# A change to a kernel

A Trainium2 kernel in Tile for eight cores. Each change is traced through the code before it is run; then its result is given, and at the end why.

## The inputs

From the reference program:

~~~python
kernel_name = 'mk_xattn_ffn_d1_seqx_r4_1bff6b'
~~~

The reference program's inputs, by name, type and shape, before any split over the cores:

~~~text
x: bfloat16 [4, 512, 512]
ctx_2048: bfloat16 [4, 512, 512]
L0_xattn_Wq: bfloat16 [512, 512]
L0_xattn_Wk: bfloat16 [512, 512]
L0_xattn_Wv: bfloat16 [512, 512]
L0_ffn_Wr: bfloat16 [512, 7]
L0_ffn_br: bfloat16 [7]
L0_ffn_gate_bias: bfloat16 [7]
L0_ffn_Wup: bfloat16 [7, 512, 512]
L0_ffn_bup: bfloat16 [7, 512]
L0_ffn_Wgate: bfloat16 [7, 512, 512]
L0_ffn_bgate: bfloat16 [7, 512]
L0_ffn_Wdown: bfloat16 [7, 512, 512]
L0_ffn_bdown: bfloat16 [7, 512]
L0_ffn_Wsu: bfloat16 [512, 512]
L0_ffn_bsu: bfloat16 [512]
L0_ffn_Wsg: bfloat16 [512, 512]
L0_ffn_bsg: bfloat16 [512]
L0_ffn_Wsd: bfloat16 [512, 512]
L0_ffn_bsd: bfloat16 [512]
~~~

## The kernel

This version passes the check below. Lines that stand in the diff are not repeated here, as marked.

~~~python
import numpy as np
import concourse.bass as bass
import concourse.tile as tile
from concourse import mybir
BF = mybir.dt.bfloat16
F32 = mybir.dt.float32
I32 = mybir.dt.int32
AF = mybir.ActivationFunctionType
OP = mybir.AluOpType
AX = mybir.AxisListType
def input_shard_spec():
    return {
        "x": (("core_a", "core_b"), "hbm", None),
        "ctx_2048": (("core_a", "core_b"), None, None),
    }
def kernel(tc, ins, outs):
    nc = tc.nc
    P = 128
    NT = 2
# ... lines 20 to 47 stand in the diff
        nc.sync.dma_start_transpose(out=wq[0][:], in_=Wq[0:P, :])
        nc.sync.dma_start_transpose(out=wk[1][:], in_=Wk[256:512, :])
# ... lines 50 to 55 stand in the diff
            for k, (nm, snm) in enumerate((("L0_ffn_Wup", "L0_ffn_Wsu"), ("L0_ffn_Wgate", "L0_ffn_Wsg"), ("L0_ffn_Wdown", "L0_ffn_Wsd"))):
                t = wpool.tile([P, 4, 512], BF, name=f"w{k}_{e}")
                src = ins[snm][:, :] if e == 0 else ins[nm][e - 1]
                nc.sync.dma_start(out=t[:], in_=src.rearrange("(t p) i -> p t i", p=P))
                ts.append(t)
            wu.append(ts[0]); wg.append(ts[1]); wd.append(ts[2])
        wr = cpool.tile([P, 4, 7], BF, name="wr")
        nc.gpsimd.dma_start(out=wr[:], in_=ins["L0_ffn_Wr"].rearrange("(t p) e -> p t e", p=P))
        brow = cpool.tile([16, 512], BF, name="brow")
        nc.gpsimd.dma_start(out=brow[0:1, :], in_=ins["L0_ffn_bsu"][None, :])
        nc.gpsimd.dma_start(out=brow[1:8, :], in_=ins["L0_ffn_bup"][:, :])
# ... lines 67 to 74 stand in the diff
        beps = cpool.tile([P, 3], F32, name="beps")
        nc.vector.memset(beps[:, 0:1], 1e-6)
# ... lines 77 to 299 stand in the diff
            cc.wait_inc(recv, 16, acquire=[every[:]])
        nc.sync.dma_start(out=out.rearrange("b (r t p) d -> p (b r) t d", r=2, t=2, p=P), in_=every[:].rearrange("p r (t d) -> p r t d", t=2))
~~~

## The check

Each version is built for the chip and then run in the instruction-level simulator with its race detector on. The run must end, and the outputs must be finite and agree with the reference within bounds. A version can fail by a data race, a semaphore race, a deadlock, NaN or inf, wrong values, a read of memory that it has not written, or a refusal by the build. The simulator fills memory that was never written with NaN and refuses most reads of bytes that still belong to an earlier tile. Tile gives a tile its slot at its first write; tiles of one tag take their slots in the order in which the code first writes them, while other ready work may be reordered; a deadlock over slots is found when the kernel is built.

## Change 1, to the kernel above

~~~diff
--- before.py
+++ after.py
@@ -20,28 +20,35 @@
     out = outs[0]
     x_in = ins["x"][0]
     ctx_in = ins["ctx_2048"][0]
-    const_np = np.zeros((P, 138), np.float32)
+    const_np = np.zeros((P, 522), np.float32)
+    ar = np.arange(P)
     const_np[:, 0:P] = np.eye(P)
-    const_np[np.arange(P), P + np.arange(P) // 16] = 1.0
-    const_np[:, 136] = (np.arange(P) // 16) % 2 == 0
-    const_np[:, 137] = (np.arange(P) // 16) % 2 == 1
+    const_np[ar, P + ar // 16] = 1.0
+    const_np[:, 136] = (ar // 16) % 2 == 0
+    const_np[:, 137] = (ar // 16) % 2 == 1
+    const_np[:, 138:266] = ar[:, None] < ar[None, :]
+    const_np[:, 266:394] = 1.0
+    const_np[:, 394:522] = ar[None, :]
     const_d = nc.inline_tensor(const_np)
     import contextlib
-    with contextlib.ExitStack() as es:
+    es = contextlib.ExitStack()
+    with es:
+        es.enter_context(tc.manual_schedule())
         cpool = es.enter_context(tc.sbuf_pool(name="const", bufs=1))
         wpool = es.enter_context(tc.sbuf_pool(name="w", bufs=1))
         work = es.enter_context(tc.sbuf_pool(name="work", bufs=2))
-        psS = es.enter_context(tc.psum_pool(name="psS", bufs=1))
-        psP = es.enter_context(tc.psum_pool(name="psP", bufs=1))
         psM = es.enter_context(tc.psum_pool(name="psM", bufs=2))
-        nc.scalar.preload_act_table_set("natural_log_exp_and_others")
+        ea = es.enter_context(contextlib.ExitStack())
+        apool = ea.enter_context(tc.sbuf_pool(name="attn", bufs=1))
+        awork = ea.enter_context(tc.sbuf_pool(name="awork", bufs=2))
+        psS = ea.enter_context(tc.psum_pool(name="psS", bufs=1))
         xt = cpool.tile([P, NT, 512], BF, name="xt")
-        nc.scalar.dma_start(out=xt[:], in_=x_in.rearrange("(t p) d -> p t d", p=P))
-        cst = cpool.tile([P, 138], F32, name="cst")
+        nc.sync.dma_start(out=xt[:], in_=x_in.rearrange("(t p) d -> p t d", p=P))
+        cst = cpool.tile([P, 522], F32, name="cst")
         nc.gpsimd.dma_start(out=cst[:], in_=const_d[:, :])
-        wq = [cpool.tile([P, 4, P], BF, name="wq0"), cpool.tile([P, 4, 384], BF, name="wq1")]
-        wk = [cpool.tile([P, 4, 256], BF, name=f"wk{i}") for i in range(4)]
-        ctxT = cpool.tile([P, 4, 512], BF, name="ctxT")
+        wq = [apool.tile([P, 4, P], BF, name="wq0"), apool.tile([P, 4, 384], BF, name="wq1")]
+        wk = [apool.tile([P, 4, 256], BF, name=f"wk{i}") for i in range(4)]
+        ctxT = apool.tile([P, 4, 512], BF, name="ctxT")
         Wq, Wk, Wv = ins["L0_xattn_Wq"], ins["L0_xattn_Wk"], ins["L0_xattn_Wv"]
         nc.sync.dma_start_transpose(out=wk[0][:], in_=Wk[0:256, :])
         nc.sync.dma_start_transpose(out=ctxT[:], in_=ctx_in)
@@ -50,6 +57,7 @@
         nc.sync.dma_start_transpose(out=wq[1][:], in_=Wq[P:512, :])
         nc.sync.dma_start_transpose(out=wk[2][:], in_=Wv[0:256, :])
         nc.sync.dma_start_transpose(out=wk[3][:], in_=Wv[256:512, :])
+        nc.scalar.preload_act_table_set("natural_log_exp_and_others")
         wu, wg, wd = [], [], []
         for e in range(8):
             ts = []
@@ -67,8 +75,8 @@
         nc.gpsimd.dma_start(out=brow[8:9, :], in_=ins["L0_ffn_bsg"][None, :])
         nc.gpsimd.dma_start(out=brow[9:16, :], in_=ins["L0_ffn_bgate"][:, :])
         bd = cpool.tile([8, 512], BF, name="bd")
-        nc.gpsimd.dma_start(out=bd[0:1, :], in_=ins["L0_ffn_bsd"][None, :])
-        nc.gpsimd.dma_start(out=bd[1:8, :], in_=ins["L0_ffn_bdown"][:, :])
+        nc.gpsimd.dma_start(out=bd[7:8, :], in_=ins["L0_ffn_bsd"][None, :])
+        nc.gpsimd.dma_start(out=bd[0:7, :], in_=ins["L0_ffn_bdown"][:, :])
         gb = cpool.tile([P, 2, 7], BF, name="gb")
         nc.gpsimd.dma_start(out=gb[:, 0, :], in_=ins["L0_ffn_br"][None, :].to_broadcast([P, 7]))
         nc.gpsimd.dma_start(out=gb[:, 1, :], in_=ins["L0_ffn_gate_bias"][None, :].to_broadcast([P, 7]))
@@ -77,223 +85,389 @@
         nc.vector.memset(beps[:, 1:2], 1e-5)
         nc.vector.memset(beps[:, 2:3], -4.0)
         zer = cpool.tile([P, 512], BF, name="zer")
-        nc.gpsimd.memset(zer[:], 0.0)
+        nc.vector.memset(zer[:], 0.0)
         selw = cpool.tile([P, 184], BF, name="selw")
-        nc.gpsimd.memset(selw[:], 0.0)
+        nc.vector.memset(selw[:], 0.0)
+        Vp = apool.tile([P, 4, 32, 17], BF, name="Vp")
+        nc.gpsimd.memset(Vp[:, :, :, 16:17], 1.0)
+        pw = psM.tile([P, 512], F32, name="pw", tag="M")
+        for i in range(12):
+            nc.tensor.matmul(pw[:], zer[:, 0:P], zer[:], start=True, stop=True)
         ident = cpool.tile([P, P], BF, name="ident")
         nc.vector.tensor_copy(ident[:], cst[:, 0:P])
         nc.vector.tensor_copy(selw[:, 56:64], cst[:, P:P + 8])
         selT = cpool.tile([P, 8, P], BF, name="selT")
-        nc.gpsimd.tensor_copy(selT[:].rearrange("p c (g i) -> p (c g) i", i=16), cst[:, 0:64].unsqueeze(2).to_broadcast([P, 64, 16]))
+        def build_selT(c0, c1):
+            nc.vector.tensor_copy(selT[:, c0:c1, :].rearrange("p c (g i) -> p (c g) i", i=16), cst[:, 8 * c0:8 * c1].unsqueeze(2).to_broadcast([P, 8 * (c1 - c0), 16]))
         st = work.tile([P, NT, 6], F32, name="lnst")
         mv = work.tile([P, NT, 2], F32, name="lnmv")
         for t in range(NT):
             nc.vector.bn_stats(st[:, t, :], xt[:, t, :])
+        for t in range(NT):
             nc.vector.bn_aggr(mv[:, t, :], st[:, t, :])
         rs1 = work.tile([P, NT], F32, name="rs1")
         nc.scalar.activation(rs1[:], mv[:, :, 1], AF.Ln, bias=beps[:, 1:2])
         nc.scalar.activation(rs1[:], rs1[:], AF.Exp, scale=-0.5)
-        xnT = cpool.tile([P, 4, 256], BF, name="xnT")
+        build_selT(0, 1)
+        build_selT(4, 5)
+        xnT = apool.tile([P, 4, 256], BF, name="xnT")
         for t in range(NT):
-            xn = work.tile([P, 512], BF, name="xn", tag="xn")
+            xn = awork.tile([P, 512], BF, name="xn", tag="xn")
             nc.vector.tensor_scalar(xn[:], xt[:, t, :], mv[:, t, 0:1], rs1[:, t:t + 1], op0=OP.subtract, op1=OP.mult)
             pt = psM.tile([P, 4, P], BF, name="pt", tag="M")
             for k in range(4):
                 nc.tensor.transpose(pt[:, k, :], xn[:, k * P:(k + 1) * P], ident[:])
-            nc.vector.tensor_copy(xnT[:, :, t * P:(t + 1) * P], pt[:])
-        KT = [cpool.tile([P, 512], BF, name=f"KT{j}") for j in range(4)]
-        Qm = [cpool.tile([P, NT, 2, P], BF, name=f"Qm{j}") for j in range(4)]
-        Vp = cpool.tile([P, 4, 32, 17], BF, name="Vp")
-        nc.gpsimd.memset(Vp[:, :, :, 16:17], 1.0)
-        def qk_group(js, tag, act):
-            kr, qr = {}, {}
-            sqs = []
-            for j in js:
-                pk = psM.tile([P, 512], F32, name="pk", tag="M")
+            if t == 0:
+                nc.scalar.copy(xnT[:, :, t * P:(t + 1) * P], pt[:])
+            else:
+                nc.vector.tensor_copy(xnT[:, :, t * P:(t + 1) * P], pt[:])
+        KT = [apool.tile([P, 512], BF, name=f"KT{j}") for j in range(4)]
+        Qm = [apool.tile([P, NT, 2, P], BF, name=f"Qm{j}") for j in range(4)]
+        kr, qr, sk, sq = {}, {}, {}, {}
+        def k_raw(j, act=False):
+            pk = psM.tile([P, 512], F32, name="pk", tag="M")
+            for k in range(4):
+                nc.tensor.matmul(pk[:], wk[j][:, k, 0:256:2], ctxT[:, k, :], start=(k == 0), stop=(k == 3))
+            kr[j] = awork.tile([P, 512], BF, name="kr", tag="kr", bufs=3)
+            sk[j] = awork.tile([P, 512], BF, name="sk", tag="sk", bufs=2)
+            nc.vector.tensor_copy(kr[j][:], pk[:])
+            if act:
+                nc.scalar.activation(sk[j][:], pk[:], AF.Square)
+            else:
+                nc.vector.tensor_tensor(sk[j][:], kr[j][:], kr[j][:], op=OP.mult)
+        def q_raw(j, act=False):
+            pq = psM.tile([P, 256], F32, name="pq", tag="M")
+            for k in range(4):
+                lw = wq[0][:, k, :] if j == 0 else wq[1][:, k, (j - 1) * P:j * P]
+                nc.tensor.matmul(pq[:], lw, xnT[:, k, :], start=(k == 0), stop=(k == 3))
+            qr[j] = awork.tile([P, 256], BF, name="qr", tag="qr", bufs=3)
+            sq[j] = awork.tile([P, 256], BF, name="sq", tag="sq", bufs=2)
+            nc.vector.tensor_copy(qr[j][:], pq[:])
+            if act:
+                nc.scalar.activation(sq[j][:], pq[:], AF.Square)
+            else:
+                nc.vector.tensor_tensor(sq[j][:], qr[j][:], qr[j][:], op=OP.mult)
+        def rs_group(js):
+            pss = psM.tile([P, 512], F32, name="pss", tag="M")
+            for i, j in enumerate(js):
+                nc.tensor.matmul(pss[:], selw[:, 56 - 8 * j:184 - 8 * j], sk[j][:], start=(i == 0), stop=False)
+                nc.tensor.matmul(pss[:], selw[:, 24 - 8 * j:152 - 8 * j], sq[j][:].unsqueeze(1).to_broadcast([P, 2, 256]), start=False, stop=(i == len(js) - 1))
+            rs = awork.tile([P, 512], F32, name="rs", tag="rs", bufs=1)
+            nc.scalar.activation(rs[:], pss[:], AF.Ln, scale=1.0 / 16, bias=beps[:, 0:1])
+            rsb = awork.tile([P, 512], BF, name="rsb", tag="rsb")
+            nc.scalar.activation(rsb[:], rs[:], AF.Exp, scale=-0.5)
+            return rsb
+        def scale_kq(j, rsb):
+            pr2 = psM.tile([P, 256], F32, name="pr2", tag="M")
+            nc.tensor.matmul(pr2[:], selT[:, 4 + j, :], rsb[:, 0:256], start=True, stop=True)
+            pr = psM.tile([P, 512], F32, name="pr", tag="M")
+            nc.tensor.matmul(pr[:], selT[:, j, :], rsb[:], start=True, stop=True)
+            for par in range(2):
+                nc.vector.scalar_tensor_tensor(Qm[j][:, :, par, :], qr[j][:].rearrange("p (t q) -> p t q", t=2), cst[:, 136 + par:137 + par],
+                                               pr2[:].rearrange("p (t q) -> p t q", t=2), op0=OP.mult, op1=OP.mult)
+            nc.vector.tensor_tensor(KT[j][:], kr[j][:], pr[:], op=OP.mult)
+        def v_part(half, mt):
+            pvh = psM.tile([P, 256], F32, name="pvh", tag="M")
+            for q in range(2):
                 for k in range(4):
-                    nc.tensor.matmul(pk[:], wk[j][:, k, 0:256:2], ctxT[:, k, :], start=(k == 0), stop=(k == 3))
-                kr[j] = work.tile([P, 512], BF, name="kr", tag="kr", bufs=4)
-                nc.vector.tensor_copy(kr[j][:], pk[:])
-                sk = work.tile([P, 512], BF, name="sk", tag="sk", bufs=3)
-                if act:
-                    nc.scalar.activation(sk[:], pk[:], AF.Square)
-                else:
-                    nc.vector.tensor_tensor(sk[:], kr[j][:], kr[j][:], op=OP.mult)
-                pq = psM.tile([P, 256], F32, name="pq", tag="M")
-                for k in range(4):
-                    lw = wq[0][:, k, :] if j == 0 else wq[1][:, k, (j - 1) * P:j * P]
-                    nc.tensor.matmul(pq[:], lw, xnT[:, k, :], start=(k == 0), stop=(k == 3))
-                qr[j] = work.tile([P, 256], BF, name="qr", tag="qr", bufs=4)
-                nc.vector.tensor_copy(qr[j][:], pq[:])
-                sq = work.tile([P, 256], BF, name="sq", tag="sq", bufs=3)
-                if act:
-                    nc.scalar.activation(sq[:], pq[:], AF.Square)
-                else:
-                    nc.vector.tensor_tensor(sq[:], qr[j][:], qr[j][:], op=OP.mult)
-                sqs.append((j, sk, sq))
-            pss = psM.tile([P, 512], F32, name="pss", tag="M")
-            for i, (j, sk, sq) in enumerate(sqs):
-                nc.tensor.matmul(pss[:], selw[:, 56 - 8 * j:184 - 8 * j], sk[:], start=(i == 0), stop=False)
-                nc.tensor.matmul(pss[:], selw[:, 24 - 8 * j:152 - 8 * j], sq[:].unsqueeze(1).to_broadcast([P, 2, 256]), start=False, stop=(i == len(sqs) - 1))
-            rs = work.tile([P, 512], F32, name="rs", tag="rs")
-            nc.scalar.activation(rs[:], pss[:], AF.Ln, scale=1.0 / 16, bias=beps[:, 0:1])
-            rsb = work.tile([P, 512], BF, name="rsb", tag="rsb")
-            nc.scalar.activation(rsb[:], rs[:], AF.Exp, scale=-0.5)
-            for j in js:
-                pr = psM.tile([P, 512], F32, name="pr", tag="M")
-                nc.tensor.matmul(pr[:], selT[:, j, :], rsb[:], start=True, stop=True)
-                nc.vector.tensor_tensor(KT[j][:], kr[j][:], pr[:], op=OP.mult)
-                pr2 = psM.tile([P, 256], F32, name="pr2", tag="M")
-                nc.tensor.matmul(pr2[:], selT[:, 4 + j, :], rsb[:, 0:256], start=True, stop=True)
-                for par in range(2):
-                    nc.vector.scalar_tensor_tensor(Qm[j][:, :, par, :], qr[j][:].rearrange("p (t q) -> p t q", t=2), cst[:, 136 + par:137 + par],
-                                                   pr2[:].rearrange("p (t q) -> p t q", t=2), op0=OP.mult, op1=OP.mult)
-        def v_half(half):
-            for mt in range(4):
-                pvv_ = psM.tile([P, 256], F32, name="pvh", tag="M")
-                for q in range(2):
-                    for k in range(4):
-                        nc.tensor.matmul(pvv_[:, q * P:(q + 1) * P], ctxT[:, k, mt * P:(mt + 1) * P], wk[2 * half + q][:, k, 1:256:2], start=(k == 0), stop=(k == 3))
-                nc.vector.tensor_copy(Vp[:, mt, half * 16:half * 16 + 16, 0:16], pvv_[:].rearrange("p (h d) -> p h d", d=16))
+                    nc.tensor.matmul(pvh[:, q * P:(q + 1) * P], ctxT[:, k, mt * P:(mt + 1) * P], wk[2 * half + q][:, k, 1:256:2], start=(k == 0), stop=(k == 3))
+            nc.vector.tensor_copy(Vp[:, mt, half * 16:half * 16 + 16, 0:16], pvh[:].rearrange("p (h d) -> p h d", d=16))
         Sb = psS.tile([P, 4, 2, 256], F32, name="Sb")
         x2 = cpool.tile([P, NT, 512], F32, name="x2")
-        x2T = cpool.tile([P, 4, 256], BF, name="x2T")
-        pT = cpool.tile([8, NT, P], BF, name="pT")
-        prob = cpool.tile([P, NT, 8], F32, name="prob")
-        cnt = [0]
-        def attn_block(T, j, pv):
-            for mt in range(4):
-                b = cnt[0] % 2
-                cnt[0] += 1
-                for rg in range(4):
-                    nc.tensor.matmul(Sb[:, rg, b, :], KT[j][32 * rg:32 * rg + 32, mt * P:(mt + 1) * P],
-                                     Qm[j][32 * rg:32 * rg + 32, T, :, :], start=True, stop=True)
-                pp = work.tile([P, 4, 256], BF, name="pp", tag="pp", bufs=3)
-                nc.scalar.activation(pp[:], Sb[:, :, b, :], AF.Exp, scale=0.25, bias=beps[:, 2:3])
-                for rg in range(4):
-                    for par in range(2):
-                        h = 8 * j + 2 * rg + par
-                        nc.tensor.matmul(pv[:, h // 16, (h % 16) * 17:(h % 16) * 17 + 17], pp[:, rg, par * P:(par + 1) * P],
-                                         Vp[:, mt, h, :], start=False, stop=(mt == 3), skip_group_check=True)
-        def pv_tile():
-            pv = psP.tile([P, 2, 512], F32, name="pv", tag="pv")
-            for b in range(2):
-                nc.tensor.matmul(pv[:, b, 0:272], zer[:, 0:P], zer[:, 0:272], start=True, stop=False, skip_group_check=True)
-            return pv
-        def attn_post(T, pv):
-            pvv = pv[:, :, 0:272].rearrange("p b (h c) -> p b h c", c=17)
-            rz = work.tile([P, 2, 16], F32, name="rz", tag="rz")
-            nc.vector.reciprocal(rz[:], pvv[:, :, :, 16])
-            at = work.tile([P, 512], F32, name="at", tag="at", bufs=1)
-            for b in range(2):
-                nc.vector.tensor_tensor(at[:, b * 256:(b + 1) * 256].rearrange("p (h d) -> p h d", d=16), pvv[:, b, :, 0:16],
-                                        rz[:, b, :].unsqueeze(2).to_broadcast([P, 16, 16]), op=OP.mult)
-            nc.vector.tensor_tensor(x2[:, T, :], at[:], xt[:, T, :], op=OP.add)
-            st = work.tile([P, 6], F32, name="lnst2", tag="lnst2")
-            nc.vector.bn_stats(st[:], x2[:, T, :])
-            mv = work.tile([P, 2], F32, name="lnmv2", tag="lnmv2")
-            nc.vector.bn_aggr(mv[:], st[:])
-            rs = work.tile([P, 1], F32, name="rs2", tag="rs2")
-            nc.scalar.activation(rs[:], mv[:, 1:2], AF.Ln, bias=beps[:, 1:2])
-            nc.scalar.activation(rs[:], rs[:], AF.Exp, scale=-0.5)
+        x2T = [cpool.tile([P, 4, P], BF, name=f"x2T{t}") for t in range(NT)]
+        xh = [cpool.tile([P, 512], BF, name=f"xh{t}") for t in range(NT)]
+        order = [(0, 0), (1, 0), (0, 1), (1, 1), (0, 2), (0, 3), (1, 2), (1, 3)]
+        steps = [(T, j, mt) for (T, j) in order for mt in range(4)]
+        pps, exps, pvt = {}, {}, {}
+        def emit_S(i):
+            T, j, mt = steps[i]
+            for rg in range(4):
+                ins_ = nc.tensor.matmul(Sb[:, rg, i % 2, :], KT[j][32 * rg:32 * rg + 32, mt * P:(mt + 1) * P],
+                                        Qm[j][32 * rg:32 * rg + 32, T, :, :], start=True, stop=True)
+                if i >= 1:
+                    tc.declare_no_dep(ins_.ins, exps[i - 1].ins, reason="other half of the score banks")
+                Ss.setdefault(i, []).append(ins_)
+        Ss = {}
+        def emit_exp(i):
+            pps[i] = awork.tile([P, 4, 256], BF, name="pp", tag="pp", bufs=4)
+            exps[i] = nc.scalar.activation(pps[i][:], Sb[:, :, i % 2, :], AF.Exp, scale=0.25, bias=beps[:, 2:3])
+            for ins_ in Ss.get(i - 1, []):
+                tc.declare_no_dep(exps[i].ins, ins_.ins, reason="other half of the score banks")
+            for ins_ in Ss.get(i + 1, []):
+                tc.declare_no_dep(exps[i].ins, ins_.ins, reason="other half of the score banks")
+        def emit_PV(i):
+            T, j, mt = steps[i]
+            if (T, j // 2) not in pvt:
+                pvt[(T, j // 2)] = pv = psS.tile([P, 512], F32, name="pv", tag=f"pv{T}")
+                nc.tensor.matmul(pv[:, 0:272], zer[:, 0:P], zer[:, 0:272], start=True, stop=False, skip_group_check=True)
+            pv = pvt[(T, j // 2)]
+            for rg in range(4):
+                for par in range(2):
+                    h = 8 * j + 2 * rg + par
+                    nc.tensor.matmul(pv[:, (h % 16) * 17:(h % 16) * 17 + 17], pps[i][:, rg, par * P:(par + 1) * P],
+                                     Vp[:, mt, h, :], start=False, stop=(mt == 3), skip_group_check=True)
+        st2 = [cpool.tile([P, 2, 6], F32, name=f"st2_{t}") for t in range(NT)]
+        def post_half(T, half):
+            pvv = pvt[(T, half)][:, 0:272].rearrange("p (h c) -> p h c", c=17)
+            rz = work.tile([P, 16], F32, name="rz", tag="rz")
+            nc.vector.reciprocal(rz[:], pvv[:, :, 16])
+            at = work.tile([P, 256], F32, name="at", tag="at")
+            nc.vector.tensor_tensor(at[:].rearrange("p (h d) -> p h d", d=16), pvv[:, :, 0:16], rz[:].unsqueeze(2).to_broadcast([P, 16, 16]), op=OP.mult)
+            hs = slice(256 * half, 256 * half + 256)
+            nc.vector.tensor_tensor(x2[:, T, hs], at[:], xt[:, T, hs], op=OP.add)
+            nc.vector.bn_stats(st2[T][:, half, :], x2[:, T, hs])
+        mv2, rs2, xl = {}, {}, {}
+        def ln2_stat(T):
+            mv2[T] = work.tile([P, 2], F32, name="mv2", tag="mv2")
+            nc.vector.bn_aggr(mv2[T][:], st2[T][:].rearrange("p a b -> p (a b)"))
+        def ln2_rstd(T):
+            rs2[T] = work.tile([P, 1], F32, name="rs2", tag="rs2")
+            nc.scalar.activation(rs2[T][:], mv2[T][:, 1:2], AF.Ln, bias=beps[:, 1:2])
+            nc.scalar.activation(rs2[T][:], rs2[T][:], AF.Exp, scale=-0.5)
+        def ln2_apply(T):
             xf = work.tile([P, 512], F32, name="xf", tag="xf", bufs=1)
-            nc.vector.tensor_scalar(xf[:], x2[:, T, :], mv[:, 0:1], rs[:], op0=OP.subtract, op1=OP.mult)
-            xh = work.tile([P, 512], BF, name="xh", tag="xh")
-            nc.vector.tensor_copy(xh[:], xf[:])
-            xl = work.tile([P, 512], BF, name="xl", tag="xl")
-            nc.vector.tensor_tensor(xl[:], xf[:], xh[:], op=OP.subtract)
-            pt = psM.tile([P, 8, P], BF, name="pt2", tag="M")
-            for k in range(4):
-                nc.tensor.transpose(pt[:, k, :], xh[:, k * P:(k + 1) * P], ident[:])
-            nc.vector.tensor_copy(x2T[:, :, T * P:(T + 1) * P], pt[:, 0:4, :])
-            for k in range(4):
-                nc.tensor.transpose(pt[:, 4 + k, :], xl[:, k * P:(k + 1) * P], ident[:])
+            nc.vector.tensor_scalar(xf[:], x2[:, T, :], mv2[T][:, 0:1], rs2[T][:], op0=OP.subtract, op1=OP.mult)
+            nc.vector.tensor_copy(xh[T][:], xf[:])
+            xl[T] = work.tile([P, 512], BF, name="xl", tag="xl")
+            nc.vector.tensor_tensor(xl[T][:], xf[:], xh[T][:], op=OP.subtract)
+        def ln2_tr(T, eng):
+            pt = psM.tile([P, 4, P], BF, name="pt2", tag="M")
+            for k in range(4):
+                nc.tensor.transpose(pt[:, k, :], xh[T][:, k * P:(k + 1) * P], ident[:])
+            eng(x2T[T][:], pt[:])
+        pgs = {}
+        def gate_mm(T, eng):
+            pt = psM.tile([P, 4, P], BF, name="pt3", tag="M")
+            for k in range(4):
+                nc.tensor.transpose(pt[:, k, :], xl[T][:, k * P:(k + 1) * P], ident[:])
             xlT = work.tile([P, 4, P], BF, name="xlT", tag="xlT")
-            nc.vector.tensor_copy(xlT[:], pt[:, 4:8, :])
+            eng(xlT[:], pt[:])
             pg = psM.tile([P, 8], F32, name="pg", tag="M")
             for k in range(4):
-                nc.tensor.matmul(pg[:, 0:7], x2T[:, k, T * P:(T + 1) * P], wr[:, k, :], start=(k == 0), stop=False)
+                nc.tensor.matmul(pg[:, 0:7], x2T[T][:, k, :], wr[:, k, :], start=(k == 0), stop=False)
             for k in range(4):
                 nc.tensor.matmul(pg[:, 0:7], xlT[:, k, :], wr[:, k, :], start=False, stop=(k == 3))
+            pgs[T] = pg
+        mk, gmt, pen2, prob = {}, {}, {}, {}
+        def top2(T):
+            pg = pgs[T]
+            gbi = work.tile([P, 8], F32, name="gbi", tag="gbi")
+            nc.gpsimd.memset(gbi[:, 7:8], -3.0e38)
+            nc.vector.tensor_tensor(gbi[:, 0:7], pg[:, 0:7], gbs[:, 0:7], op=OP.add)
             g = work.tile([P, 8], F32, name="g", tag="g")
             nc.vector.tensor_tensor(g[:, 0:7], pg[:, 0:7], gb[:, 0, :], op=OP.add)
-            gbi = work.tile([P, 8], F32, name="gbi", tag="gbi")
-            nc.gpsimd.memset(gbi[:], -3.0e38)
-            nc.vector.tensor_tensor(gbi[:, 0:7], g[:, 0:7], gb[:, 1, :], op=OP.add)
             m8 = work.tile([P, 8], F32, name="m8", tag="m8")
             nc.vector.max(m8[:], gbi[:])
+            mk[T] = cpool.tile([P, 7], BF, name=f"mk{T}")
+            nc.vector.tensor_scalar(mk[T][:], gbi[:, 0:7], m8[:, 1:2], None, op0=OP.is_ge)
             pen = work.tile([P, 8], F32, name="pen", tag="pen")
             nc.vector.tensor_scalar(pen[:, 0:7], gbi[:, 0:7], m8[:, 1:2], -1.0e30, op0=OP.is_lt, op1=OP.mult)
-            gm = work.tile([P, 8], F32, name="gm", tag="gm")
-            nc.vector.tensor_tensor(gm[:, 0:7], g[:, 0:7], pen[:, 0:7], op=OP.add)
+            pen2[T] = cpool.tile([P, 7], F32, name=f"pen2_{T}")
+            nc.vector.tensor_scalar(pen2[T][:], gbi[:, 0:7], m8[:, 1:2], 1000.0, op0=OP.is_lt, op1=OP.mult)
+            gmt[T] = work.tile([P, 8], F32, name="gm", tag="gm")
+            nc.vector.tensor_tensor(gmt[T][:, 0:7], g[:, 0:7], pen[:, 0:7], op=OP.add)
+        def probs(T):
             nmx = work.tile([P, 1], F32, name="nmx", tag="nmx")
-            nc.vector.tensor_reduce(nmx[:], gm[:, 0:7], axis=AX.X, op=OP.max, negate=True)
+            nc.vector.tensor_reduce(nmx[:], gmt[T][:, 0:7], axis=AX.X, op=OP.max, negate=True)
             ex = work.tile([P, 8], F32, name="ex", tag="ex")
             se = work.tile([P, 1], F32, name="se", tag="se")
-            nc.scalar.activation(ex[:, 0:7], gm[:, 0:7], AF.Exp, bias=nmx[:], accum_out=se[:])
+            nc.scalar.activation(ex[:, 0:7], gmt[T][:, 0:7], AF.Exp, bias=nmx[:], accum_out=se[:])
             rse = work.tile([P, 1], F32, name="rse", tag="rse")
             nc.vector.reciprocal(rse[:], se[:])
-            nc.gpsimd.memset(prob[:, T, 0:1], 1.0)
-            nc.vector.tensor_scalar(prob[:, T, 1:8], ex[:, 0:7], rse[:], None, op0=OP.mult)
+            prob[T] = cpool.tile([P, 8], F32, name=f"prob{T}")
+            nc.gpsimd.memset(prob[T][:, 7:8], 1.0)
+            nc.vector.tensor_scalar(prob[T][:, 0:7], ex[:, 0:7], rse[:], None, op0=OP.mult)
+        OH = [cpool.tile([P, 7, P], BF, name=f"OH{t}") for t in range(NT)]
+        posm = {}
+        def positions(T):
+            pp_ = psM.tile([P, 8], F32, name="ppos", tag="M")
+            nc.tensor.matmul(pp_[:, 0:7], LT[:], mk[T][:], start=True, stop=(T == 0))
+            if T == 1:
+                nc.tensor.matmul(pp_[:, 0:7], ones[:], mk[0][:], start=False, stop=True)
+            posm[T] = cpool.tile([P, 7], F32, name=f"posm{T}")
+            nc.vector.tensor_tensor(posm[T][:], pp_[:, 0:7], pen2[T][:], op=OP.add)
+        def onehot(T, e):
+            nc.vector.tensor_scalar(OH[T][:, e - 1, :], iot[:], posm[T][:, e - 1:e], None, op0=OP.is_equal)
+        uTs, hbs, gTs = {}, {}, {}
+        def up(e, key, rhs, tag, pool):
+            pu = pool.tile([P, 4, P], F32, name="pu", tag=tag)
+            for it in range(4):
+                for k in range(4):
+                    nc.tensor.matmul(pu[:, it, :], wu[e][:, k, it * P:(it + 1) * P], rhs[:, k, :], start=(k == 0), stop=(k == 3))
+            uTs[key] = u = work.tile([P, 4, P], BF, name="uT", tag="uT", bufs=3)
+            nc.vector.tensor_tensor(u[:], pu[:], bT[:, :, e:e + 1].to_broadcast([P, 4, P]), op=OP.add)
+        def gate(e, key, tag, pool):
+            u = uTs[key]
+            ph = pool.tile([P, 4, P], F32, name="ph", tag=tag)
+            hbs[key] = hb = work.tile([P, 4, P], BF, name="hb", tag="hb", bufs=3)
+            for ih in range(2):
+                for it in (2 * ih, 2 * ih + 1):
+                    for k in range(4):
+                        nc.tensor.matmul(ph[:, it, :], wg[e][:, k, it * P:(it + 1) * P], u[:, k, :], start=(k == 0), stop=(k == 3))
+                sl = slice(2 * ih, 2 * ih + 2)
+                nc.vector.tensor_tensor(hb[:, sl, :], ph[:, sl, :], bT[:, sl, 8 + e:9 + e].to_broadcast([P, 2, P]), op=OP.add)
+        def act_g(key):
+            u, hb = uTs[key], hbs[key]
+            th = work.tile([P, 4, P], BF, name="th", tag="th")
+            a = work.tile([P, 4, P], BF, name="aa", tag="aa")
+            gTs[key] = gT = work.tile([P, 4, P], BF, name="gT", tag="gT", bufs=3)
+            for ih in range(2):
+                sl = slice(2 * ih, 2 * ih + 2)
+                nc.scalar.activation(th[:, sl, :], hb[:, sl, :], AF.Tanh, scale=0.5)
+            for ih in range(2):
+                sl = slice(2 * ih, 2 * ih + 2)
+                nc.vector.scalar_tensor_tensor(a[:, sl, :], th[:, sl, :], 1.0, hb[:, sl, :], op0=OP.add, op1=OP.mult)
+                nc.vector.tensor_tensor(gT[:, sl, :], a[:, sl, :], u[:, sl, :], op=OP.mult)
+        k_raw(0, act=True)
+        q_raw(0, act=True)
+        rsb0 = rs_group([0])
+        k_raw(1)
+        v_part(0, 0)
+        scale_kq(0, rsb0)
+        build_selT(1, 4)
+        build_selT(5, 8)
+        gbs = cpool.tile([P, 7], F32, name="gbs")
+        LT = cpool.tile([P, P], BF, name="LT")
+        ones = cpool.tile([P, P], BF, name="ones")
+        iot = cpool.tile([P, P], BF, name="iot")
+        bT = cpool.tile([P, 4, 16], F32, name="bT")
+        def misc_consts():
+            nc.vector.tensor_tensor(gbs[:], gb[:, 0, :], gb[:, 1, :], op=OP.add)
+            nc.vector.tensor_copy(LT[:], cst[:, 138:266])
+            nc.vector.tensor_copy(ones[:], cst[:, 266:394])
+            nc.vector.tensor_copy(iot[:], cst[:, 394:522])
+            ptb = psM.tile([P, 4, 16], BF, name="ptb", tag="M")
+            for k in range(4):
+                nc.tensor.transpose(ptb[:, k, :], brow[:, k * P:(k + 1) * P], ident[0:16, 0:16])
+            nc.vector.tensor_copy(bT[:], ptb[:])
+        box = {}
+        fill = {
+            0: [lambda: q_raw(1)],
+            1: [lambda: v_part(0, 1)],
+            2: [lambda: v_part(0, 2)],
+            3: [lambda: v_part(0, 3), lambda: box.__setitem__("r1", rs_group([1]))],
+            4: [lambda: scale_kq(1, box["r1"])],
+            5: [misc_consts],
+            6: [lambda: k_raw(2)],
+            7: [lambda: q_raw(2)],
+            8: [lambda: k_raw(3)],
+            9: [lambda: q_raw(3)],
+            10: [lambda: box.__setitem__("r2", rs_group([2, 3]))],
+            11: [lambda: scale_kq(2, box["r2"])],
+            12: [lambda: scale_kq(3, box["r2"])],
+            13: [lambda: v_part(1, 0)],
+            14: [lambda: v_part(1, 1)],
+            15: [lambda: v_part(1, 2)],
+            16: [lambda: v_part(1, 3)],
+            25: [lambda: post_half(0, 1), lambda: ln2_stat(0)],
+            28: [lambda: ln2_rstd(0), lambda: ln2_apply(0)],
+            29: [lambda: ln2_tr(0, nc.vector.tensor_copy), lambda: gate_mm(0, nc.vector.tensor_copy), lambda: top2(0)],
+            30: [lambda: probs(0), lambda: up(0, "s0", x2T[0], "M", psM)],
+            31: [lambda: gate(0, "s0", "M", psM), lambda: positions(0)],
+        }
+        n = len(steps)
+        emit_S(0)
+        for i in range(n):
+            emit_exp(i)
+            if i + 1 < n:
+                emit_S(i + 1)
+            if i >= 1:
+                emit_PV(i - 1)
+                if i - 1 == 11:
+                    post_half(0, 0)
+                if i - 1 == 15:
+                    post_half(1, 0)
+            for f in fill.get(i, []):
+                f()
+        emit_PV(n - 1)
+        post_half(1, 1)
+        ln2_stat(1)
+        ln2_rstd(1)
+        act_g("s0")
+        ea.close()
+        psE = es.enter_context(tc.psum_pool(name="psE", bufs=1))
+        acc = [psE.tile([P, 512], F32, name=f"acc{t}") for t in range(NT)]
+        def down_shared(T):
+            for k in range(4):
+                nc.tensor.matmul(acc[T][:], gTs[f"s{T}"][:, k, :], wd[0][:, k, :], start=(k == 0), stop=False, skip_group_check=True)
+        ln2_apply(1)
+        for e in range(1, 8):
+            onehot(0, e)
+        ln2_tr(1, nc.scalar.copy)
+        gate_mm(1, nc.scalar.copy)
+        down_shared(0)
+        top2(1)
+        up(0, "s1", x2T[1], "U", psE)
+        positions(1)
+        onehot(1, 1)
+        onehot(1, 2)
+        probs(1)
+        for e in range(3, 8):
+            onehot(1, e)
+        OHw = {}
+        pTe = {}
+        def combT(e):
+            for T in range(NT):
+                w = work.tile([P, P], BF, name="ohw", tag="ohw", bufs=4)
+                nc.vector.tensor_scalar(w[:], iot[:], posm[T][:, e - 1:e], prob[T][:, e - 1:e], op0=OP.is_equal, op1=OP.mult)
+                OHw[(T, e)] = w
+            pt = psM.tile([P, 2, P], BF, name="ptc", tag="M")
+            for T in range(NT):
+                nc.tensor.transpose(pt[:, T, :], OHw[(T, e)][:], ident[:])
+            pTe[e] = work.tile([P, 2, P], BF, name="pTe", tag="pTe", bufs=3)
+            nc.vector.tensor_copy(pTe[e][:], pt[:])
+        xss = {}
+        def gather(e):
+            pgx = psM.tile([P, 4, P], F32, name="pgx", tag="M")
+            for k in range(4):
+                for T in range(NT):
+                    nc.tensor.matmul(pgx[:, k, :], xh[T][:, k * P:(k + 1) * P], OH[T][:, e - 1, :], start=(T == 0), stop=(T == 1))
+            xss[e] = work.tile([P, 4, P], BF, name="xs", tag="xs")
+            nc.scalar.copy(xss[e][:], pgx[:])
+        ys = {}
+        def down(e):
+            py = psE.tile([P, 512], F32, name="py", tag="D", bufs=2)
+            for k in range(4):
+                nc.tensor.matmul(py[:], gTs[e][:, k, :], wd[e][:, k, :], start=(k == 0), stop=(k == 3))
+            ys[e] = work.tile([P, 512], BF, name="ys", tag="ys")
+            nc.scalar.mul(ys[e][:], py[:], 0.5)
+        def combine(e, last=False):
+            for T in range(NT):
+                nc.tensor.matmul(acc[T][:], pTe[e][:, T, :], ys[e][:], start=False, stop=last, skip_group_check=True)
+        def bias_out(T):
             pb = work.tile([P, 8], BF, name="pb", tag="pb")
-            nc.vector.tensor_copy(pb[:], prob[:, T, :])
+            nc.vector.tensor_copy(pb[:], prob[T][:])
             ppt = psM.tile([8, P], BF, name="ppt", tag="M")
             nc.tensor.transpose(ppt[:], pb[:], ident[:])
-            nc.vector.tensor_copy(pT[:, T, :], ppt[:])
-            pbd = psM.tile([P, 512], F32, name="pbd", tag="M")
-            nc.tensor.matmul(pbd[:], pT[:, T, :], bd[:], start=True, stop=True)
-            nc.vector.tensor_tensor(x2[:, T, :], x2[:, T, :], pbd[:], op=OP.add)
-        qk_group([0], "a", True)
-        pv0 = pv_tile()
-        v_half(0)
-        attn_block(0, 0, pv0)
-        qk_group([1, 2, 3], "b", False)
-        attn_block(0, 1, pv0)
-        v_half(1)
-        attn_block(0, 2, pv0)
-        attn_block(0, 3, pv0)
-        attn_post(0, pv0)
-        pv1 = pv_tile()
-        for j in range(4):
-            attn_block(1, j, pv1)
-        attn_post(1, pv1)
-        ptb = psM.tile([P, 4, 16], BF, name="ptb", tag="M")
-        for k in range(4):
-            nc.tensor.transpose(ptb[:, k, :], brow[:, k * P:(k + 1) * P], ident[0:16, 0:16])
-        bT = cpool.tile([P, 4, 16], F32, name="bT")
-        nc.vector.tensor_copy(bT[:], ptb[:])
-        bTh = cpool.tile([P, 4, 16], F32, name="bTh")
-        nc.vector.tensor_scalar(bTh[:], ptb[:], 0.5, None, op0=OP.mult)
-        for e in range(8):
-            uT = work.tile([P, 4, 256], BF, name="uT", tag="uT")
-            for ih in range(2):
-                pu = psM.tile([P, 2, 256], F32, name="pu", tag="M")
-                for i2 in range(2):
-                    it = ih * 2 + i2
-                    for k in range(4):
-                        nc.tensor.matmul(pu[:, i2, :], wu[e][:, k, it * P:(it + 1) * P], x2T[:, k, :], start=(k == 0), stop=(k == 3))
-                nc.vector.tensor_tensor(uT[:, 2 * ih:2 * ih + 2, :], pu[:], bT[:, 2 * ih:2 * ih + 2, e:e + 1].to_broadcast([P, 2, 256]), op=OP.add)
-            th = work.tile([P, 4, 256], BF, name="th", tag="th")
-            gT = work.tile([P, 4, 256], BF, name="gT", tag="gT")
-            for ih in range(2):
-                ph = psM.tile([P, 2, 256], F32, name="ph", tag="M")
-                for i2 in range(2):
-                    it = ih * 2 + i2
-                    for k in range(4):
-                        nc.tensor.matmul(ph[:, i2, :], wg[e][:, k, it * P:(it + 1) * P], uT[:, k, :], start=(k == 0), stop=(k == 3))
-                    nc.scalar.activation(th[:, it, :], ph[:, i2, :], AF.Tanh, scale=0.5, bias=bTh[:, it, 8 + e:9 + e])
-                    nc.vector.scalar_tensor_tensor(th[:, it, :], th[:, it, :], 1.0, uT[:, it, :], op0=OP.add, op1=OP.mult)
-                    nc.vector.scalar_tensor_tensor(gT[:, it, :], ph[:, i2, :], bT[:, it, 8 + e:9 + e], th[:, it, :], op0=OP.add, op1=OP.mult)
-            for T in range(NT):
-                pe = psM.tile([P, 512], F32, name="pe", tag="M")
-                for k in range(4):
-                    nc.tensor.matmul(pe[:], gT[:, k, T * P:(T + 1) * P], wd[e][:, k, :], start=(k == 0), stop=(k == 3))
-                hp = work.tile([P, 1], F32, name="hp", tag="hp")
-                nc.vector.tensor_scalar(hp[:], prob[:, T, e:e + 1], 0.5, None, op0=OP.mult)
-                nc.vector.scalar_tensor_tensor(x2[:, T, :], pe[:], hp[:], x2[:, T, :], op0=OP.mult, op1=OP.add)
+            pTb = work.tile([8, P], BF, name="pTb", tag="pTb")
+            nc.vector.tensor_copy(pTb[:], ppt[:])
+            nc.tensor.matmul(acc[T][:], pTb[:], bd[:], start=False, stop=False, skip_group_check=True)
+        gather(1)
+        gate(0, "s1", "H", psE)
+        act_g("s1")
+        for e in range(1, 8):
+            up(e, e, xss[e], "U", psE)
+            if e < 7:
+                gather(e + 1)
+            if e == 1:
+                down_shared(1)
+            else:
+                down(e - 1)
+            gate(e, e, "H", psE)
+            act_g(e)
+            combT(e)
+            if e == 1:
+                bias_out(0)
+                bias_out(1)
+            else:
+                combine(e - 1)
+        down(7)
+        combine(7, last=True)
         ob = cpool.tile([P, NT, 512], BF, name="ob")
-        nc.vector.tensor_copy(ob[:], x2[:])
-        every = cpool.tile([P, 8, NT * 512], BF, name="every")
+        opool = es.enter_context(tc.sbuf_pool(name="opool", bufs=1))
+        every = opool.tile([P, 8, NT * 512], BF, name="every")
+        for T in range(NT):
+            nc.vector.tensor_tensor(ob[:, T, :], acc[T][:], x2[:, T, :], op=OP.add)
         with tc.collective(replica_groups=[list(range(8))], shared_outs=[every[:]], sems=1) as cc:
             (recv,) = cc.sems
             cc.remote_dma_broadcast_einops(every[:], ob[:].rearrange("p t d -> p (t d)"), remote_sem=recv, repeat="R p f -> S p R f")
~~~

### Trace

1. Hunk by hunk.
 - Head: the constant widens to 522 columns (triangle, ones, iota). `manual_schedule` is entered. Pools are split: `psM` (2 slots), inner `ea` with `apool`, `awork`, `psS`. `psP` goes.
 - The table preload moves, and the bias rows of `bd` are permuted (shared row to 7).
 - Body: `selT` in parts, `pw` warm-up matmuls, K/Q/V work cut into functions interleaved with 32 attention steps, `declare_no_dep` between score matmuls and exps, `pv` one bank per T under tags `pv0`, `pv1`.
 - FFN: shared expert dense, routed experts gathered into 128 slots through `OH`, accumulation in PSUM `acc`, pools switched by `ea.close()`, `every` in a late `opool`.

2. PSUM space. During attention: `Sb` is 4·2·256·4 = 8192 bytes, four banks; `pv0` and `pv1` two; `psM` two. Total 8. After `ea.close()`: `acc0`, `acc1`, U, H, two D, plus `psM` two, again 8. `pu`, `ph`, `pgx` are 4·128·4 = 2048 bytes, one bank each. It fits exactly.

3. SBUF space in bytes per partition. `w`: 24·4096 = 98304. `const`: about 25152. `attn`: 30976. `awork`: `pp` 8192, `kr` 3072, the rest 10752, so 22016. `work`: about 29408. Sum 205856 against about 208 KiB, about 7 KiB free before small padding. `every` (16384) comes after the 52992 bytes of `ea` go. It fits.

4. Do slots block under program order? `kr` has 3: `kr[3]` at fill 8 needs `kr[0]`, last read in `scale_kq(0)` before the loop. `sk` has 2: `sk[2]` at fill 6 follows `rs_group([0])`, `sk[3]` at fill 8 follows `rs_group([1])` at fill 3. `rsb` third use at fill 10 follows `scale_kq(0)`. `pp` has 4 and PV trails by one. `gT` has 3: key 2 takes s0's slot after `down_shared(0)`, key 3 takes s1's after `down_shared(1)` at e = 1, key 4 follows `down(1)`. `gate_mm` holds `pt3` and `pg`, and `top2` reads `pg` before two further `psM` tiles. No cycle appears.

5. Are operands produced before use? `emit_S(8)` at i = 7 needs j = 1, scaled at fill 4. `emit_S(16)` at i = 15 needs j = 2, fill 11; `emit_S(20)` needs j = 3, fill 12. PV(0) at i = 1 reads `v_part(0,0)`, done before the loop; PV(3) at i = 4 reads fill 3; PV(16) at i = 17 reads fill 13. `selT` columns 0 and 4 come from the early `build_selT` calls. `pvt[(0,1)]` first written at PV(16) follows `post_half(0, 0)` at `i - 1 == 11`. `pvt[(1,1)]` at PV(24) follows `post_half(1, 0)`. Every read has its writer.

6. The removed dependencies. `tc.declare_no_dep(ins_.ins, exps[i - 1].ins, reason="other half of the score banks")`. `Sb` is `[P, 4, 2, 256]` F32: index rg steps 2048 bytes, index b steps 1024. Both halves b = 0 and b = 1 of one rg lie in the same 2 KiB bank. Step 0: S(0) writes half 0 of banks 0..3; exp(0) reads half 0 of all four. S(1), emitted next, writes half 1 of the same four banks, with its edge to exp(0) dropped. The output has M = 128 rows, so all four quadrants are touched. Bytes differ; bank and quadrant do not.

7. Does anything else order exp(i) and S(i+1)? S(i+1) still waits for exp(i−1), the same half. exp(i) waits for S(i). On TensorE, S(i+1) comes directly after S(i) or the fill work; it precedes PV(i−1) and PV(i), so PV's wait on `pp` does not stand before it. Middle trip i = 12: S(13) waits exp(11); exp(12) waits S(12); the fill before S(13) is that of trip 11, none of which reads exp(12). Trip i = 30: S(31) waits exp(29) and fill work, not exp(30). So ScalarE may read banks 0..3 while TensorE writes them. In trip 0, S(1) is ready immediately after S(0), just as exp(0) is, so overlap is to be expected.

8. Is a different address enough? The Trainium skill, in PSUM - Partial Sum Buffer, says two engines on one bank and quadrant at once raise a collision, disjoint columns included, and that readers then mostly get wrong data. The tracker that would have serialised the pair is exactly what the declared exemption bypasses. This is a bank conflict that nothing orders. The other declared pair, exp(i) against S(i−1), is harmless, since S(i−1) precedes S(i) on TensorE and exp(i) waits for S(i).

9. The FFN arithmetic. `act_g` gives `th = tanh(0.5 h)`, `a = (th + 1) * hb`, `gT = a * u`, which is 2·silu(h)·u. Routed: `nc.scalar.mul(ys[e][:], py[:], 0.5)` supplies the half. Shared: `nc.tensor.matmul(acc[T][:], gTs[f"s{T}"][:, k, :], wd[0][:, k, :], ...)` goes straight into `acc`, and `ob` adds `acc` to `x2` unscaled. `wd[0]` is a plain DMA of `L0_ffn_Wsd`. The removed code had `hp` = 0.5·prob for e = 0 too. The shared expert's product is therefore doubled: a second fault, of a size depending on weights that are not shown.

10. Routing. `LT` with p < q counts earlier tokens; T = 1 adds `ones` times `mk[0]`; unselected ones get +1000 and match no `iot` value. 256 tokens at top two of seven average 73 per expert against 128 slots; overflow depends on data. `bd` row 7 pairs with `prob` column 7 = 1.0, which is consistent. `acc` starts with `start=(k == 0)` in `down_shared` before bias and combine, so its accumulation is sound.

11. Weighing. The score-bank conflict is open from the first trip and recurs through all 32 steps, during the run and before outputs are compared. The doubled shared expert shows only at comparison, and only if the weights make it large enough. If the detector judged by bytes alone, wrong values would be the likely outcome. The forecast is a PSUM bank conflict between the exp read and the next score matmul.

Verdict before the run: it fails with a data race (chance of passing: 12 in 100).

### Result

The version failed with a data race.

~~~text
concourse.bass_interp.WorkerRaceCondition: Worker process crashed during simulation: 1 (exit code 1), 2 (exit code 1), 3 (exit code 1), 4 (exit code 1), 5 (exit code 1), 6 (exit code 1), 7 (exit code 1), 8 (exit code 1)
Worker 1 raised bass_rust.PsumBankConflict: PSUM bank conflict (core 0): Activation READ(Sb_261) and the earlier PE WRITE(Sb_261) both use PSUM bank 2, partitions 0-31, and nothing orders them: the earlier instruction is PE instruction #98 and engine Activation is only synchronized with PE instructions through #96. Two engines may not access one 2048-byte PSUM bank within the same 32-partition quadrant at the same time, reads included and whether or not their bytes overlap (here partitions 0-127 on PE and 0-127 on Activation): the bank is one single-ported RAM per partition and the hardware do [cut]
Prior Instruction I-335 :  PE Matmult out=[dt.float32@Sb_261_set+256:[[2048, 128], [1, 256]]] in=[dt.bfloat16@Qm0_257_set:[[512, 32], [1, 256]], dt.bfloat16@KT0_253_set+128:[[512, 32], [1, 128]]] start_tensor_calc=True stop_tensor_calc=True tile_size=(32, 128) tile_position=(0, 0) ldweights=False  layer=timed_kernel
Current Instruction I-334 : ACT Activation wait:S[PE_88]>=48 out=[dt.bfloat16@pp_333_set:[[1024, 128], [1, 1024]]] in=[dt.float32@Sb_261_set:[[2048, 128], [512, 4], [1, 256]], dt.float32@beps_198_set+2:[[3, 128], [1, 1]], 0.25, 0] func=ActivationFunctionType.Exp  update:S[Activation_88]++1 layer=timed_kernel
Prior Instruction Traceback:
File "kernel.py", line 373, in kernel
emit_S(i + 1)
File "kernel.py", line 185, in emit_S
ins_ =
~~~

## Trying a fix

Step 6 found it: the exemption in `emit_S` leaves exp(0), I-334, synchronized through PE #96 only, against the S(1) write #98, I-335, in bank 2. The repair restores bank ordering by removing the `Sb` exemptions. Step 9's doubled shared product is halved in `act_g`.

~~~diff
--- before.py
+++ after.py
@@ -183,17 +183,9 @@
             T, j, mt = steps[i]
             for rg in range(4):
-                ins_ = nc.tensor.matmul(Sb[:, rg, i % 2, :], KT[j][32 * rg:32 * rg + 32, mt * P:(mt + 1) * P],
-                                        Qm[j][32 * rg:32 * rg + 32, T, :, :], start=True, stop=True)
-                if i >= 1:
-                    tc.declare_no_dep(ins_.ins, exps[i - 1].ins, reason="other half of the score banks")
-                Ss.setdefault(i, []).append(ins_)
-        Ss = {}
+                nc.tensor.matmul(Sb[:, rg, i % 2, :], KT[j][32 * rg:32 * rg + 32, mt * P:(mt + 1) * P],
+                                 Qm[j][32 * rg:32 * rg + 32, T, :, :], start=True, stop=True)
         def emit_exp(i):
             pps[i] = awork.tile([P, 4, 256], BF, name="pp", tag="pp", bufs=4)
             exps[i] = nc.scalar.activation(pps[i][:], Sb[:, :, i % 2, :], AF.Exp, scale=0.25, bias=beps[:, 2:3])
-            for ins_ in Ss.get(i - 1, []):
-                tc.declare_no_dep(exps[i].ins, ins_.ins, reason="other half of the score banks")
-            for ins_ in Ss.get(i + 1, []):
-                tc.declare_no_dep(exps[i].ins, ins_.ins, reason="other half of the score banks")
         def emit_PV(i):
             T, j, mt = steps[i]
@@ -318,5 +310,5 @@
                 sl = slice(2 * ih, 2 * ih + 2)
                 nc.vector.scalar_tensor_tensor(a[:, sl, :], th[:, sl, :], 1.0, hb[:, sl, :], op0=OP.add, op1=OP.mult)
-                nc.vector.tensor_tensor(gT[:, sl, :], a[:, sl, :], u[:, sl, :], op=OP.mult)
+                nc.vector.scalar_tensor_tensor(gT[:, sl, :], a[:, sl, :], 0.5, u[:, sl, :], op0=OP.mult, op1=OP.mult)
         k_raw(0, act=True)
         q_raw(0, act=True)
@@ -431,5 +423,5 @@
                 nc.tensor.matmul(py[:], gTs[e][:, k, :], wd[e][:, k, :], start=(k == 0), stop=(k == 3))
             ys[e] = work.tile([P, 512], BF, name="ys", tag="ys")
-            nc.scalar.mul(ys[e][:], py[:], 0.5)
+            nc.scalar.copy(ys[e][:], py[:])
         def combine(e, last=False):
             for T in range(NT):
~~~

Without the exemptions, S(i+1) waits for exp(i), and exp(i+1) for S(i+1); PV and the fills add no cycle. Each row group keeps its own bank, and no space total changes. Halving `gT` scales shared and routed products once each, with `ys` now a copy. What remains uncertain is the unrun second half: tokens beyond 128 slots of an expert. A pass is more likely than not. Chance of passing: 73 in 100.

The patched version passed the check.

The pass confirms that removing the exemptions ends the reported conflict; the patched version was not run on a chip. The patch cures the fault, since with this layout exp(i) and S(i+1) share banks and must be ordered. It gives up the overlap of the two that the change declared. The halving in `act_g` agrees with the removed `hp`, but no run tested that hunk alone.

## Why change 1 failed

The rule is in the message and in the Trainium skill's PSUM page: two engines may not access one bank within one quadrant at once, even in disjoint bytes. Before the change the halves of `Sb` also alternated, by `cnt[0] % 2`, but no exemption was declared, so Tile's same-bank ordering stood. A chip would be harmed where the accesses overlap: the page reports a collision error and mostly wrong data for the reader.

The trace in hindsight. The forecast was right; steps 6 to 8 decided it.

Step 9 holds by the code: `act_g` gives 2·silu·u and `down_shared` adds it unscaled, while the removed `hp` was 0.5·prob for e = 0 too. The failing run did not reach it. The patched version halves `gT` instead of `ys`, and no run shows whether the doubled product alone would have failed the comparison.

Step 7 is inexact on one point: where trip i−1 has no fill, S(i+1) comes after PV(i−2), not directly after S(i). PV(i−2) waits for exp(i−2) and not for exp(i), so the conclusion stands. Step 11 says all 32 steps, but exp(31) has no score matmul after it, so there are 31 such pairs.

Step 10 left expert overflow to the data; the pass shows that it did not push these outputs out of bounds.

To carry over. When a change exempts two engines' accesses to one PSUM tile from ordering, compute the byte stride between the parts: if both lie in one 2048-byte bank and quadrant, disjoint bytes do not make the exemption sound.
